# A change to a kernel

A Trainium2 kernel in raw Bass. Each change is traced through the code before it is run; then its result is given, and at the end why.

## The inputs

The reference program's inputs, by name, type and shape:

~~~text
x: float32 [32, 64, 512]
ctx_1024: float32 [32, 64, 128]
g_xattn: float32 [1]
g_ffn: float32 [1]
L0_xattn_Wq: float32 [64, 64]
L0_xattn_Wk: float32 [64, 64]
L0_xattn_Wv: float32 [64, 64]
L0_xattn_Wskip: float32 [64, 64]
L0_ffn_up: float32 [16, 32, 128]
L0_ffn_down: float32 [16, 128, 32]
L0_ffn_perm: int32 [512]
~~~

## The kernel

This version passes the check below.

~~~python
from contextlib import ExitStack
import concourse.bass as bass
from concourse import mybir
from concourse.alu_op_type import AluOpType as ALU
ACT = mybir.ActivationFunctionType
AX = mybir.AxisListType
F32 = mybir.dt.float32
F32R = mybir.dt.float32r
I32 = mybir.dt.int32
U32 = mybir.dt.uint32
EPS = 1e-5
def build_block(nc, x_head, x_rest, ctx, perm, gates, wq, wk, wv_t, wskip_t, up, down, out):
    P = 128
    N, HEAD_ROWS = x_head.shape
    ROWS = HEAD_ROWS + x_rest.shape[1]
    M = ctx.shape[1]
    C = wq.shape[0]
    HEADS, MH, DH = down.shape
    NT = N // P
    UNITS = HEADS // 2
    PAIRS = ROWS // P
    CH = 512
    CHUNKS = ROWS // CH
    PPC = CH // P
    HPT = P // DH
    PARTS = 3
    K_UP = PARTS * DH
    LATE = 2
    UNSTAGED = 6
    WARM_UP = 8
    SCALE = 1.0 / float(C) ** 0.5
    es = ExitStack()
    def sb(name, shape, dt=F32):
        return es.enter_context(nc.sbuf_tensor(name, shape, dt))
    def sem(name):
        return es.enter_context(nc.semaphore(name))
    with es:
        xt = sb("xt", [P, NT, ROWS])
        x_rows = sb("x_rows", [P, 4, N])
        stack_pairs = PAIRS - LATE
        with ExitStack() as below:
            def sb_below(name, shape):
                return below.enter_context(nc.sbuf_tensor(name, shape, F32))
            raw_floats = HPT * NT * MH + 7 * C
            sb_below("stack_head", [P, HPT * stack_pairs * N - raw_floats])
            up_raw = sb_below("up_raw", [K_UP, HPT, NT * MH])
            wv_raw = sb_below("wv_raw", [P, 2, C])
            ws_raw = sb_below("ws_raw", [P, 2, C])
            wk_sb = sb_below("wk_sb", [C, 2, C])
            wq_sb = sb_below("wq_sb", [C, C])
        stack = sb("stack", [P, HPT, stack_pairs, N], F32R)
        with ExitStack() as below:
            probs = [sb_below(f"probs{h}", [P, 4, M]) for h in range(2)]
            pn = [sb_below(f"pn{h}", [P, 4, M]) for h in range(2)]
            probs_t = [sb_below(f"probs_t{s}", [P, 2, NT, P]) for s in range(2)]
        late = sb("late", [P, HPT, LATE, N], F32R)
        x_stage = sb("x_stage", [P, 2, N])
        ctx_stage = [sb(f"ctx_stage{s}", [P, M]) for s in range(2)]
        xn_both = sb("xn", [P, 2, N])
        xn = [xn_both[:, s, :] for s in range(2)]
        x1 = [sb(f"x1_{s}", [P, N]) for s in range(2)]
        xn2 = sb("xn2", [P, N])
        kq = [sb(f"kq{s}", [P, 2, M]) for s in range(2)]
        vt = [sb(f"vt{s}", [P, 2, C]) for s in range(2)]
        high = [sb(f"high{s}", [P, NT, P], F32R) for s in range(2)]
        low = [sb(f"low{s}", [P, NT, P], F32R) for s in range(2)]
        neg_max = [sb(f"neg_max{h}", [P, 4]) for h in range(2)]
        sums = [sb(f"sums{h}", [P, 4]) for h in range(2)]
        inv_sum = [sb(f"inv_sum{h}", [P, 4]) for h in range(2)]
        bn1 = sb("bn1", [P, 6])
        bn2 = sb("bn2", [P, 6])
        stats1 = [sb(f"stats1_{s}", [P, 2]) for s in range(2)]
        stats2 = [sb(f"stats2_{s}", [P, 2]) for s in range(2)]
        var1 = sb("var1", [P, 1])
        var2 = sb("var2", [P, 1])
        rstd1 = [sb(f"rstd1_{s}", [P, 1]) for s in range(2)]
        rstd2 = [sb(f"rstd2_{s}", [P, 1]) for s in range(2)]
        minus_half = sb("minus_half", [P, 1])
        minus_one = sb("minus_one", [P, 1])
        eps = sb("eps", [P, 1])
        neg_mean2 = [sb(f"neg_mean2_{s}", [P, 1]) for s in range(2)]
        ident = sb("ident", [P, P])
        perm_sb = sb("perm_sb", [P, NT], I32)
        out_index = sb("out_index", [P, CHUNKS, NT], I32)
        gates_sb = sb("gates_sb", [P, 2])
        tanh_g = sb("tanh_g", [P, 2])
        wkq = sb("wkq", [P, 2, C])
        wv_sb = sb("wv_sb", [P, 2 * C])
        ws_sb = sb("ws_sb", [P, 2 * C])
        up_w = sb("up_w", [K_UP, HPT, NT * MH], F32R)
        down_sb = sb("down_sb", [P, HEADS, DH])
        hidden = [x_stage[:, :, :], x_rows[:, 0:2, :], xn_both[:, :, :], x_rows[:, 2:4, :]]
        wide = [es.enter_context(nc.psum_tensor(f"wide{b}", [P, 2, 512], F32)) for b in range(4)]
        (score_0, score_1), (kqv_bank, probs_t_0), (probs_t_1, x1_bank), (x_bank, xn2_bank) = \
            [[w[:, b, :] for b in range(2)] for w in wide]
        score_bank, probs_t_bank = [score_0, score_1], [probs_t_0, probs_t_1]
        def up_banks(c, u):
            if isinstance(c, int) and c == 0:
                return wide[u % 2]
            return wide[(0, 1, 3)[u % 3]]
        down_bank = [probs_t_1, x1_bank]
        s_perm = sem("perm_loaded")
        s_wkq = sem("wkq_loaded")
        s_gates = sem("gates_loaded")
        s_wvs = sem("wv_wskip_loaded")
        s_up = sem("up_loaded")
        s_down = sem("down_loaded")
        s_zero = sem("dve_zeroed")
        s_ident = sem("identity_made")
        s_half = sem("constants_set")
        s_index = sem("index_made")
        s_tanh = sem("tanh_made")
        s_wkq_mm = sem("wkq_multiplied")
        s_wkq_sb = sem("wkq_ready")
        s_wvs_sb = sem("wv_wskip_ready")
        s_up_high = sem("up_high_ready")
        s_up_low = sem("up_low_ready")
        s_down_sb = sem("down_ready")
        s_head = [sem(f"x_head_gathered{t}") for t in range(NT)]
        s_rest = sem("x_rest_gathered")
        s_xstage = [sem(f"x_staged{s}") for s in range(2)]
        s_cstage = [sem(f"ctx_staged{s}") for s in range(2)]
        s_t0 = sem("x_transposed")
        s_xevac = sem("x_rows_stored")
        s_bn1a = sem("bn1_done")
        s_st1 = sem("stats1_done")
        s_var1 = sem("var1_done")
        s_rstd1 = sem("rstd1_done")
        s_xn = sem("xn_ready")
        s_kqv = sem("kq_v_multiplied")
        s_kq_sb = sem("kq_stored")
        s_vt_sb = sem("v_stored")
        s_score = sem("scores_ready")
        s_max = sem("max_ready")
        s_exp = sem("exp_done")
        s_inv = sem("inv_sum_ready")
        s_pn = sem("probs_normalised")
        s_pt = sem("probs_transposed")
        s_pt_sb = [sem(f"probs_t_stored{h}") for h in range(2)]
        s_skip = sem("skip_done")
        s_att = sem("attention_done")
        s_x1 = sem("x1_ready")
        s_bn2a = sem("bn2_done")
        s_st2 = sem("stats2_done")
        s_var2 = sem("var2_done")
        s_neg = sem("neg_mean2_ready")
        s_rstd2 = sem("rstd2_ready")
        s_xn2 = sem("xn2_ready")
        s_x1t = sem("x1_transposed")
        s_x1t_sb = sem("x1_t_stored")
        s_xn2t = sem("xn2_transposed")
        s_high = sem("high_ready")
        s_low = sem("low_ready")
        s_stack = [sem(f"stacked{s}") for s in range(2)]
        s_upmm = sem("up_multiplied")
        s_gelu = sem("gelu_done")
        s_downmm = sem("down_multiplied")
        s_res = sem("result_ready")
        s_out = sem("result_stored")
        block = es.enter_context(nc.Block())
        def pipeline(engine, step, end):
            for i in range(-2, 4):
                step(i, i % 4)
            with engine.Fori(1, PAIRS // 4 - 1) as k:
                for slot in range(4):
                    step(4 * k + slot, slot)
            for i in range(PAIRS - 4, end):
                step(i, i % 4)
        def in_place(i):
            return not isinstance(i, int) or i not in (0, 1)
        def has(q):
            return not isinstance(q, int) or 0 <= q < PAIRS
        def past(q, least):
            return not isinstance(q, int) or q >= least
        def pair_rows(q):
            return bass.ds(q * P, P)
        def staged(q, s, first=0):
            return 8 * (q - s - first) + 16
        def store_probs_t(engine, copy, q, s, h):
            if has(q):
                engine.wait_ge(s_pt, 2 * q + h + 1)
                if past(q, 2):
                    engine.wait_ge(s_att, q - 1)
                copy(probs_t[s][:, :, 2 * h:2 * h + 2, :].rearrange("m b t n -> m b (t n)"),
                     probs_t_bank[h].rearrange("m (b n) -> m b n", b=2)).then_inc(s_pt_sb[h], 1)
        def store_x1_t(engine, copy, q):
            if has(q):
                engine.wait_ge(s_x1t, q + 1)
                copy(xt[:, :, pair_rows(q)], x_bank.rearrange("p (t r) -> p t r", t=NT)).then_inc(s_x1t_sb, 1)
        def store_high(engine, copy, q, s):
            if has(q):
                engine.wait_ge(s_xn2t, q + 1)
                if past(q, 2):
                    engine.wait_ge(s_stack[s], PARTS * 8 * (q - s))
                copy(high[s][:, :, :], xn2_bank.rearrange("p (t r) -> p t r", t=NT)).then_inc(s_high, 1)
        @block.sync
        def _(sp):
            sp.dma_start(perm_sb[:, :], perm).then_inc(s_perm, 16)
            sp.dma_start(wq_sb[:, :], wq).then_inc(s_wkq, 16)
            sp.dma_start(gates_sb[:, :], gates.to_broadcast([P, 2])).then_inc(s_gates, 16)
            def stage_x(q, s):
                if has(q) and past(q, UNSTAGED):
                    if past(q, UNSTAGED + 2):
                        sp.wait_ge(s_t0, q - 1)
                    sp.wait_ge(s_rest, 16 * NT)
                    sp.dma_start(x_stage[:, s, :].rearrange("n (t r) -> n t r", t=NT), xt[:, :, pair_rows(q)])\
                      .then_inc(s_xstage[s], 16)
            def stage_ctx(q, s):
                if has(q):
                    if past(q, 2):
                        sp.wait_ge(s_kqv, q - 1)
                    sp.dma_start(ctx_stage[s][:, :], ctx[pair_rows(q), :]).then_inc(s_cstage[s], 16)
            def step(i, slot):
                s = slot % 2
                stage_ctx(i + 2, s)
                if isinstance(i, int) and i == -2:
                    for b in range(2):
                        half = slice(b * C, (b + 1) * C)
                        sp.dma_start(wv_raw[half, b, :], wv_t).then_inc(s_wvs, 16)
                        sp.dma_start(ws_raw[half, b, :], wskip_t).then_inc(s_wvs, 16)
                if isinstance(i, int) and i == -1:
                    for part in range(PARTS):
                        sp.dma_start(up_raw[part * DH:(part + 1) * DH, :, :], up)\
                          .then_inc(s_up, 16)
                if isinstance(i, int) and i == 1:
                    sp.dma_start(down_sb[:, :, :], down.rearrange("h m d -> m h d")).then_inc(s_down, 16)
                if has(i - 3):
                    q, o = i - 3, 1 - s
                    sp.wait_ge(s_low, q + 1)
                    if isinstance(q, int) and q == PAIRS - LATE:
                        sp.wait_ge(s_att, PAIRS)
                    for part, src in enumerate((high, low, high)):
                        group = slice(part * DH, (part + 1) * DH)
                        if isinstance(q, int) and q >= PAIRS - LATE:
                            to = late[group, :, q - (PAIRS - LATE), :]
                        else:
                            to = stack[group, :, bass.ds(q, 1), :].rearrange("p g a n -> p g (a n)")
                        sp.dma_start(to.bitcast(F32), src[o][:, :, :].rearrange("p t r -> p (t r)").bitcast(F32))\
                          .then_inc(s_stack[o], 16)
                stage_x(i + 4, s)
            pipeline(sp, step, PAIRS + 3)
        @block.gpsimd
        def _(pool):
            pool.memset(ident[:, :], 0.0).then_inc(s_ident, 1)
            pool.memset(minus_half[:, :], -0.5).then_inc(s_half, 1)
            pool.memset(minus_one[:, :], -1.0).then_inc(s_half, 1)
            pool.memset(eps[:, :], EPS).then_inc(s_half, 1)
            pool.wait_ge(s_ident, 1)
            pool.affine_select(out=ident[:, :], in_=ident[:, :], compare_op=ALU.not_equal, fill=1.0,
                               base=0, pattern=[[-1, P]], channel_multiplier=1).then_inc(s_ident, 1)
            pool.wait_ge(s_perm, 16)
            for t in range(NT):
                pool.indirect_dma_start(
                    xt[:, t, 0:HEAD_ROWS], None, x_head,
                    bass.IndirectOffsetOnAxis(ap=perm_sb[:, t:t + 1].bitcast(U32), axis=0)).then_inc(s_head[t], 16)
            def gather_rest(t):
                pool.indirect_dma_start(
                    xt[:, t, HEAD_ROWS:ROWS], None, x_rest,
                    bass.IndirectOffsetOnAxis(ap=perm_sb[:, t:t + 1].bitcast(U32), axis=0)).then_inc(s_rest, 16)
            pool.wait_ge(s_half, 3)
            def rstd(var, stats, to, done_var, done, q):
                pool.tensor_tensor(var[:, :], stats[:, 1:2], eps[:, :], ALU.add).then_inc(done_var, 1)
                pool.wait_ge(done_var, q + 1)
                pool.tensor_tensor(to[:, :], var[:, :], minus_half[:, :], ALU.pow).then_inc(done, 1)
            def normalise(q, h):
                if has(q):
                    pool.wait_ge(s_inv, 2 * q + h + 1)
                    if past(q, 1):
                        pool.wait_ge(s_pt, 2 * q + h - 1)
                    pool.tensor_tensor(pn[h][:, :, :], probs[h][:, :, :],
                                       inv_sum[h][:, :].unsqueeze(2).to_broadcast([P, 4, M]),
                                       ALU.mult).then_inc(s_pn, 1)
            def step(i, slot):
                s = slot % 2
                if has(i - 2):
                    q = i - 2
                    pool.wait_ge(s_st2, q + 1)
                    if past(q, 1):
                        pool.wait_ge(s_xn2t, q)
                    pool.tensor_tensor(neg_mean2[s][:, :], stats2[s][:, 0:1], minus_one[:, :], ALU.mult).then_inc(s_neg, 1)
                    rstd(var2, stats2[s], rstd2[s], s_var2, s_rstd2, q)
                    pool.wait_ge(s_half, 3)
                    pool.wait_ge(s_rstd2, q + 1)
                    pool.wait_ge(s_neg, q + 1)
                    pool.tensor_scalar(xn2[:, :].rearrange("p (t d g) -> p t g d", t=NT, g=HPT),
                                       x1[s][:, :].rearrange("p (t g d) -> p t g d", t=NT, g=HPT), neg_mean2[s][:, 0:1], rstd2[s][:, 0:1],
                                       ALU.add, ALU.mult).then_inc(s_xn2, 1)
                if has(i + 1):
                    q, o = i + 1, 1 - s
                    pool.wait_ge(s_st1, q + 1)
                    rstd(var1, stats1[o], rstd1[o], s_var1, s_rstd1, q)
                if isinstance(i, int) and i == -1:
                    gather_rest(0)
                    gather_rest(1)
                if isinstance(i, int) and i == 0:
                    gather_rest(2)
                normalise(i, 0)
                normalise(i, 1)
                if isinstance(i, int) and i == 0:
                    gather_rest(3)
            pipeline(pool, step, PAIRS + 2)
            pool.wait_ge(s_index, CHUNKS)
            for c in range(CHUNKS):
                for t in range(NT):
                    tile = c * NT + t
                    pool.wait_ge(s_res, tile + 1)
                    pool.indirect_dma_start(
                        out, bass.IndirectOffsetOnAxis(ap=out_index[:, c, t:t + 1].bitcast(U32), axis=0),
                        xt[:, t, c * CH:(c + 1) * CH], None).then_inc(s_out, 16)
            pool.wait_ge(s_out, 16 * CHUNKS * NT)
        @block.tensor
        def _(pe):
            pe.wait_ge(s_ident, 2)
            pe.wait_ge(s_wkq, 48)
            pe.matmul(kqv_bank[:, 0:C], wk_sb[:, :, :].rearrange("o b c -> o (b c)"), wq_sb[:, :],
                      start=True, stop=True).then_inc(s_wkq_mm, 1)
            def warm(count):
                for _ in range(count):
                    pe.matmul(xn2_bank[:, 0:P], ident[:, :], ident[:, :], start=True, stop=True)
            warm(WARM_UP)
            def transposes(to, of, cols=P):
                for t in range(NT):
                    last = pe.transpose(to[:, t * P:(t + 1) * P], of(t), ident[:, :])
                return last
            def scores(q, s, h):
                if has(q):
                    if h == 0:
                        if not past(q, 1):
                            pe.wait_ge(s_zero, 1)
                        pe.wait_ge(s_xn, q + 1)
                        pe.wait_ge(s_kq_sb, 2 * q + 2)
                    if past(q, 1):
                        pe.wait_ge(s_exp, 2 * q + h - 1)
                    for j in range(2):
                        t = 2 * h + j
                        last = pe.matmul(score_bank[h][:, j * 2 * M:(j + 1) * 2 * M], xn[s][:, t * P:(t + 1) * P],
                                         kq[s][:, :, :].rearrange("c b m -> c (b m)"), start=True, stop=True)
                    last.then_inc(s_score, 1)
            def probs_transposes(q, h):
                if has(q):
                    pe.wait_ge(s_pn, 2 * q + h + 1)
                    if past(q, 1):
                        pe.wait_ge(s_pt_sb[h], q)
                    for j in range(2):
                        for b in range(2):
                            at = (2 * b + j) * P
                            last = pe.transpose(probs_t_bank[h][:, at:at + P], pn[h][:, 2 * j + b, :], ident[:, :])
                    last.then_inc(s_pt, 1)
            def x_transposes(q, s):
                if has(q):
                    if past(q, 4):
                        pe.wait_ge(s_x1t_sb, q - 3)
                    elif past(q, 1):
                        pe.wait_ge(s_xevac, q)
                    if past(q, UNSTAGED):
                        pe.wait_ge(s_xstage[s], staged(q, s, UNSTAGED))
                        transposes(x_bank, lambda t: x_stage[:, s, t * P:(t + 1) * P]).then_inc(s_t0, 1)
                    else:
                        if q == PPC:
                            pe.wait_ge(s_rest, 16 * NT)
                        for t in range(NT):
                            if q == 0:
                                pe.wait_ge(s_head[t], 16)
                            last = pe.transpose(x_bank[:, t * P:(t + 1) * P], xt[:, t, q * P:(q + 1) * P], ident[:, :])
                        last.then_inc(s_t0, 1)
            def kq_and_v(q, s):
                if has(q):
                    pe.wait_ge(s_cstage[s], staged(q, s))
                    if past(q, 1):
                        pe.wait_ge(s_kq_sb, 2 * q)
                        pe.wait_ge(s_vt_sb, q)
                    else:
                        pe.wait_ge(s_wkq_sb, 2)
                        pe.wait_ge(s_wvs_sb, 2)
                    pe.matmul(kqv_bank[:, 0:M], wkq[:, :, :].rearrange("c b e -> c (b e)"), ctx_stage[s][:, :],
                              start=True, stop=True)
                    pe.matmul(kqv_bank[:, M:M + 2 * C], ctx_stage[s][:, :], wv_sb[:, :],
                              start=True, stop=True).then_inc(s_kqv, 1)
            def skip(q, s):
                if has(q):
                    if past(q, 1):
                        pe.wait_ge(s_x1, q)
                    pe.matmul(x1_bank, ws_sb[:, :], xn[s], start=True, stop=False,
                              skip_group_check=True).then_inc(s_skip, 1)
            def attention(q, s):
                if has(q):
                    pe.wait_ge(s_vt_sb, q + 1)
                    pe.wait_ge(s_pt_sb[0], q + 1)
                    pe.wait_ge(s_pt_sb[1], q + 1)
                    for b in range(2):
                        last = pe.matmul(x1_bank[b * C:(b + 1) * C, :], vt[s][:, b, :],
                                         probs_t[s][:, b, :, :].rearrange("m t n -> m (t n)"),
                                         start=False, stop=True, skip_group_check=True)
                    last.then_inc(s_att, 1)
            def x1_transposes(q, s):
                if has(q):
                    pe.wait_ge(s_x1, q + 1)
                    if has(q + 3):
                        pe.wait_ge(s_xevac, q + 4)
                    else:
                        pe.wait_ge(s_x1t_sb, q)
                    transposes(x_bank, lambda t: x1[s][:, t * P:(t + 1) * P]).then_inc(s_x1t, 1)
            def xn2_transposes(q):
                if has(q):
                    pe.wait_ge(s_xn2, q + 1)
                    if past(q, 1):
                        pe.wait_ge(s_low, q)
                    transposes(xn2_bank, lambda t: xn2[:, t * P:(t + 1) * P]).then_inc(s_xn2t, 1)
            def step(i, slot):
                s, o = slot % 2, (slot + 1) % 2
                scores(i, s, 0)
                probs_transposes(i - 1, 0)
                scores(i, s, 1)
                x1_transposes(i - 2, s)
                probs_transposes(i - 1, 1)
                if not isinstance(i, int) or i != 0:
                    kq_and_v(i + 1, o)
                skip(i - 1, o)
                attention(i - 1, o)
                if in_place(i):
                    x_transposes(i + 2, s)
                xn2_transposes(i - 2)
                if isinstance(i, int) and i == -1:
                    kq_and_v(1, 1)
                    x_transposes(2, 0)
                    warm(WARM_UP // 4)
                if isinstance(i, int) and i == 0:
                    x_transposes(3, 1)
            pipeline(pe, step, PAIRS)
            def up_unit(c, u):
                t, j = u // 2, u % 2
                if not isinstance(c, int) or c > 0 or u >= 2:
                    back = 2 if u < 2 or isinstance(c, int) and c == 0 else 3
                    pe.wait_ge(s_gelu, c * UNITS + u + 1 - back)
                for e in range(2):
                    g = 2 * j + e
                    w = up_w[:, g, t * MH:(t + 1) * MH]
                    rows = slice(t * P, (t + 1) * P)
                    if isinstance(c, int) and c == CHUNKS - 1:
                        last = pe.matmul(up_banks(c, u)[:, e, 0:LATE * P], w,
                                         stack[0:K_UP, g, PAIRS - 2 * LATE:PAIRS - LATE, rows], start=True, stop=True)
                        last = pe.matmul(up_banks(c, u)[:, e, LATE * P:CH], w, late[0:K_UP, g, :, rows],
                                         start=True, stop=True)
                    else:
                        last = pe.matmul(up_banks(c, u)[:, e, :], w, stack[0:K_UP, g, bass.ds(c * PPC, PPC), rows],
                                         start=True, stop=True)
                last.then_inc(s_upmm, 1)
            def down_tile(c, t):
                pe.wait_ge(s_gelu, c * UNITS + 2 * t + 2)
                if not isinstance(c, int) or c > 0 or t >= 2:
                    pe.wait_ge(s_res, c * NT + t - 1)
                for g in range(HPT):
                    last = pe.matmul(down_bank[t % 2][g * DH:(g + 1) * DH, :], down_sb[:, t * HPT + g, :],
                                     hidden[(2 * t + g // 2) % 4][:, g % 2, :],
                                     start=True, stop=True, skip_group_check=True)
                last.then_inc(s_downmm, 1)
            def stacked(c):
                for s in range(2):
                    pe.wait_ge(s_stack[s], (c + 1) * (PPC // 2 * PARTS * 16))
            def chunk(c):
                last = isinstance(c, int) and c + 1 == CHUNKS
                for t in range(NT):
                    if t + 1 < NT:
                        up_unit(c, 2 * t + 3)
                    if t + 2 < NT:
                        up_unit(c, 2 * t + 4)
                    if t + 1 == NT and not last:
                        up_unit(c + 1, 1)
                    down_tile(c, t)
                    if t + 2 == NT and not last:
                        stacked(c + 1)
                        up_unit(c + 1, 0)
                if not last:
                    up_unit(c + 1, 2)
            a, z = PAIRS - 2, PAIRS - 1
            probs_transposes(z, 0)
            pe.wait_ge(s_up_low, HPT)
            stacked(0)
            pe.wait_ge(s_exp, 2 * PAIRS)
            up_unit(0, 0)
            x1_transposes(a, a % 2)
            probs_transposes(z, 1)
            pe.wait_ge(s_vt_sb, PAIRS)
            pe.wait_ge(s_pt_sb[0], PAIRS)
            up_unit(0, 1)
            skip(z, z % 2)
            up_unit(0, 2)
            attention(z, z % 2)
            up_unit(0, 3)
            pe.wait_ge(s_down_sb, 1)
            down_tile(0, 0)
            up_unit(0, 4)
            xn2_transposes(a)
            x1_transposes(z, z % 2)
            up_unit(0, 5)
            down_tile(0, 1)
            up_unit(0, 6)
            up_unit(0, 7)
            xn2_transposes(z)
            down_tile(0, 2)
            stacked(1)
            up_unit(1, 0)
            up_unit(1, 1)
            down_tile(0, 3)
            pe.wait_ge(s_x1t_sb, PAIRS)
            pe.wait_ge(s_low, PAIRS)
            up_unit(1, 2)
            with pe.Fori(1, CHUNKS - 2) as c:
                chunk(c)
            chunk(CHUNKS - 2)
            chunk(CHUNKS - 1)
        @block.scalar
        def _(act):
            for b in range(2):
                act.dma_start(wk_sb[:, b, :], wk).then_inc(s_wkq, 16)
            act.wait_ge(s_gates, 16)
            act.activation(tanh_g[:, :], gates_sb[:, :], ACT.Tanh).then_inc(s_tanh, 1)
            act.wait_ge(s_wkq_mm, 1)
            act.activation(wkq[0:C, 0, :], kqv_bank[0:C, 0:C], ACT.Copy, scale=SCALE).then_inc(s_wkq_sb, 1)
            act.activation(wkq[C:P, 1, :], kqv_bank[C:P, 0:C], ACT.Copy, scale=SCALE).then_inc(s_wkq_sb, 1)
            def exps(q, h):
                if has(q):
                    act.wait_ge(s_max, 2 * q + h + 1)
                    if past(q, 1):
                        act.wait_ge(s_pn, 2 * q + h - 1)
                    for g in range(4):
                        last = act.activation(probs[h][:, g, :], score_bank[h][:, g * M:(g + 1) * M], ACT.Exp,
                                              bias=neg_max[h][:, g:g + 1], accum_out=sums[h][:, g:g + 1])
                    last.then_inc(s_exp, 1)
            def store_kq(q, s):
                if has(q):
                    act.wait_ge(s_kqv, q + 1)
                    if past(q, 2):
                        act.wait_ge(s_score, 2 * q - 2)
                    for b in range(2):
                        half = slice(b * C, (b + 1) * C)
                        act.activation(kq[s][half, b, :], kqv_bank[half, 0:M], ACT.Copy).then_inc(s_kq_sb, 1)
            def store_v(q, s):
                if has(q):
                    if past(q, 2):
                        act.wait_ge(s_att, q - 1)
                    act.activation(vt[s][:, :, :].rearrange("m b c -> m (b c)"), kqv_bank[:, M:M + 2 * C], ACT.Copy)\
                       .then_inc(s_vt_sb, 1)
            def store_x(q, slot):
                if has(q):
                    act.wait_ge(s_t0, q + 1)
                    if past(q, 4):
                        act.wait_ge(s_x1, q - 3)
                    act.activation(x_rows[:, slot, :], x_bank, ACT.Copy).then_inc(s_xevac, 1)
            def copy(to, of):
                return act.activation(to, of, ACT.Copy)
            def step(i, slot):
                s, o = slot % 2, (slot + 1) % 2
                exps(i, 0)
                store_probs_t(act, copy, i - 1, o, 1)
                if not isinstance(i, int) or i != 0:
                    store_kq(i + 1, o)
                store_x1_t(act, copy, i - 2)
                exps(i, 1)
                if not isinstance(i, int) or i != 0:
                    store_v(i + 1, o)
                if in_place(i):
                    store_x(i + 2, (slot + 2) % 4)
                if isinstance(i, int) and i == -1:
                    store_kq(1, 1)
                    store_v(1, 1)
                    store_x(2, 2)
                    act.wait_ge(s_up, 16 * PARTS)
                    act.activation(up_w[:, :, :], up_raw[:, :, :], ACT.Copy).then_inc(s_up_high, 1)
                if isinstance(i, int) and i == 0:
                    store_x(3, 3)
                store_high(act, copy, i - 2, s)
            pipeline(act, step, PAIRS)
            def gelus(c):
                for u in range(UNITS):
                    act.wait_ge(s_upmm, c * UNITS + u + 1)
                    if not isinstance(c, int) or u >= 4:
                        act.wait_ge(s_downmm, c * NT + u // 2 - 1)
                    elif u == 1:
                        act.wait_ge(s_x1, PAIRS - 2)
                    elif u == 2:
                        act.wait_ge(s_skip, PAIRS)
                    elif u == 3:
                        act.wait_ge(s_x1, PAIRS)
                    act.activation(hidden[u % 4], up_banks(c, u)[:, :, :], ACT.Gelu).then_inc(s_gelu, 1)
            gelus(0)
            with act.Fori(1, CHUNKS) as c:
                gelus(c)
        @block.vector
        def _(dve):
            dve.memset(kq[0][0:C, 1, :], 0.0)
            dve.memset(kq[0][C:P, 0, :], 0.0)
            dve.memset(kq[1][0:C, 1, :], 0.0)
            dve.memset(kq[1][C:P, 0, :], 0.0)
            for w in (wkq, wv_raw, ws_raw):
                dve.memset(w[0:C, 1, :], 0.0)
                last = dve.memset(w[C:P, 0, :], 0.0)
            last.then_inc(s_zero, 1)
            dve.wait_ge(s_zero, 1)
            dve.wait_ge(s_tanh, 1)
            dve.wait_ge(s_wvs, 64)
            for to, w in ((wv_sb, wv_raw), (ws_sb, ws_raw)):
                dve.tensor_scalar(to[:, :], w[:, :, :].rearrange("p b c -> p (b c)"), tanh_g[:, 0:1], None, ALU.mult)\
                   .then_inc(s_wvs_sb, 1)
            dve.wait_ge(s_perm, 16)
            for c in range(CHUNKS):
                dve.tensor_scalar(out_index[:, c, :], perm_sb[:, :], float(c * N), None, ALU.add)\
                   .then_inc(s_index, 1)
            def maxima(q, h):
                if has(q):
                    dve.wait_ge(s_score, 2 * q + h + 1)
                    dve.tensor_reduce(neg_max[h][:, :], score_bank[h].rearrange("n (g m) -> n g m", g=4),
                                      AX.X, ALU.max, negate=True).then_inc(s_max, 1)
            def inverses(q, h):
                if has(q):
                    dve.wait_ge(s_exp, 2 * q + h + 1)
                    dve.reciprocal(inv_sum[h][:, :], sums[h][:, :]).then_inc(s_inv, 1)
            def aggregate(bn, stats, done_bn, done, q):
                if has(q):
                    dve.wait_ge(s_zero, 1)
                    dve.wait_ge(done_bn, q + 1)
                    dve.bn_aggr(stats[:, :], bn[:, :]).then_inc(done, 1)
            def x_stats(q, slot):
                if has(q):
                    dve.wait_ge(s_xevac, q + 1)
                    if past(q, 1):
                        dve.wait_ge(s_st1, q)
                    if past(q, 2):
                        dve.wait_ge(s_xn, q - 1)
                    dve.bn_stats(bn1[:, :], x_rows[:, slot, :]).then_inc(s_bn1a, 1)
            def layernorm(q, slot):
                if has(q):
                    s = slot % 2
                    dve.wait_ge(s_rstd1, q + 1)
                    if past(q, 2):
                        dve.wait_ge(s_skip, q - 1)
                    dve.tensor_scalar(xn[s], x_rows[:, slot, :], stats1[s][:, 0:1], rstd1[s][:, 0:1],
                                      ALU.subtract, ALU.mult).then_inc(s_xn, 1)
            def residual(q, slot):
                if has(q):
                    dve.wait_ge(s_att, q + 1)
                    if past(q, 2):
                        dve.wait_ge(s_x1t, q - 1)
                        dve.wait_ge(s_xn2, q - 1)
                    dve.tensor_tensor(x1[slot % 2][:, :], x_rows[:, slot, :], x1_bank, ALU.add).then_inc(s_x1, 1)
            def x1_stats(q, s):
                if has(q):
                    dve.wait_ge(s_x1, q + 1)
                    if past(q, 1):
                        dve.wait_ge(s_st2, q)
                    dve.bn_stats(bn2[:, :], x1[s][:, :]).then_inc(s_bn2a, 1)
            def store_low(q, s):
                if has(q):
                    dve.wait_ge(s_high, q + 1)
                    dve.tensor_tensor(low[s][:, :, :], xn2_bank.rearrange("p (t r) -> p t r", t=NT),
                                      high[s][:, :, :].bitcast(F32), ALU.subtract).then_inc(s_low, 1)
            def up_low(g):
                last_copy = slice((PARTS - 1) * DH, K_UP)
                dve.wait_ge(s_up_high, 1)
                dve.tensor_tensor(up_w[last_copy, g, :], up_raw[last_copy, g, :],
                                  up_w[last_copy, g, :].bitcast(F32), ALU.subtract).then_inc(s_up_low, 1)
            def step(i, slot):
                s, o = slot % 2, (slot + 1) % 2
                if isinstance(i, int) and i == 0:
                    x_stats(1, 1)
                    aggregate(bn1, stats1[1], s_bn1a, s_st1, 1)
                    maxima(0, 0)
                    layernorm(1, 1)
                    maxima(0, 1)
                    inverses(0, 0)
                    up_low(0)
                    up_low(1)
                    inverses(0, 1)
                    up_low(2)
                    return
                x1_stats(i - 2, s)
                maxima(i, 0)
                aggregate(bn2, stats2[s], s_bn2a, s_st2, i - 2)
                x_stats(i + 1, (slot + 1) % 4)
                aggregate(bn1, stats1[o], s_bn1a, s_st1, i + 1)
                store_low(i - 3, o)
                store_probs_t(dve, dve.tensor_copy, i - 1, o, 0)
                maxima(i, 1)
                inverses(i, 0)
                if isinstance(i, int) and i == 1:
                    up_low(3)
                layernorm(i + 1, (slot + 1) % 4)
                residual(i - 1, (slot - 1) % 4)
                inverses(i, 1)
                if isinstance(i, int) and i == PAIRS - 4:
                    dve.wait_ge(s_down, 16)
                    dve.tensor_scalar(down_sb[:, :, :], down_sb[:, :, :], tanh_g[:, 1:2], None, ALU.mult)\
                       .then_inc(s_down_sb, 1)
            pipeline(dve, step, PAIRS)
            def result(c, t):
                dve.wait_ge(s_downmm, c * NT + t + 1)
                tile = xt[:, t:t + 1, bass.ds(c * CH, CH)]
                dve.tensor_tensor(tile, down_bank[t % 2].rearrange("p (a r) -> p a r", a=1), tile, ALU.add)\
                   .then_inc(s_res, 1)
            a, z = PAIRS - 2, PAIRS - 1
            store_probs_t(dve, dve.tensor_copy, z, z % 2, 0)
            x1_stats(a, a % 2)
            store_x1_t(dve, dve.tensor_copy, a)
            aggregate(bn2, stats2[a % 2], s_bn2a, s_st2, a)
            store_probs_t(dve, dve.tensor_copy, z, z % 2, 1)
            store_low(a - 1, z % 2)
            residual(z, z % 4)
            x1_stats(z, z % 2)
            dve.wait_ge(s_x1t_sb, PPC)
            result(0, 0)
            aggregate(bn2, stats2[z % 2], s_bn2a, s_st2, z)
            store_high(dve, dve.tensor_copy, a, a % 2)
            store_x1_t(dve, dve.tensor_copy, z)
            store_low(a, a % 2)
            result(0, 1)
            store_high(dve, dve.tensor_copy, z, z % 2)
            store_low(z, z % 2)
            result(0, 2)
            result(0, 3)
            dve.wait_ge(s_x1t_sb, PAIRS)
            with dve.Fori(1, CHUNKS) as c:
                for t in range(NT):
                    result(c, t)
def kernel(x, ctx_1024, g_xattn, g_ffn, L0_xattn_Wq, L0_xattn_Wk, L0_xattn_Wv, L0_xattn_Wskip,
           L0_ffn_up, L0_ffn_down, L0_ffn_perm):
    import numpy as np
    from concourse import bacc
    from concourse.bass_utils import run_bass_kernel_spmd
    batches, channels, n = x.shape
    rows = batches * channels
    head = 512
    dh, mh = L0_ffn_up.shape[1:]
    xt = np.asarray(x).reshape(rows, n).T
    ins = {
        "x_head": xt[:, :head],
        "x_rest": xt[:, head:],
        "ctx": np.asarray(ctx_1024).reshape(rows, -1),
        "perm": np.asarray(L0_ffn_perm).astype(np.int32).reshape(n // 128, 128).T,
        "gates": np.concatenate([np.asarray(g_xattn), np.asarray(g_ffn)]).reshape(1, 2),
        "wq": L0_xattn_Wq,
        "wk": L0_xattn_Wk,
        "wv_t": np.asarray(L0_xattn_Wv).T,
        "wskip_t": np.asarray(L0_xattn_Wskip).T,
        "up": np.asarray(L0_ffn_up).reshape(n // 128, 128 // dh, dh, mh)\
            .transpose(2, 1, 0, 3).reshape(dh, 128 // dh, -1),
        "down": L0_ffn_down,
    }
    nc = bacc.Bacc("TRN2", target_bir_lowering=False, num_devices=1)
    arrays, args = {}, {}
    for name, a in ins.items():
        a = np.ascontiguousarray(a)
        arrays[f"in_{name}"] = a
        args[name] = nc.dram_tensor(f"in_{name}", a.shape, mybir.dt.from_np(a.dtype), kind="ExternalInput").ap()
    chunk = 512
    out = nc.dram_tensor("out_0", (rows // chunk * n, chunk), F32, kind="ExternalOutput").ap()
    build_block(nc, out=out, **args)
    r = run_bass_kernel_spmd(nc, [arrays], core_ids=[0])
    y = r.results[0]["out_0"].reshape(rows // chunk, n, chunk)
    return np.ascontiguousarray(y.transpose(0, 2, 1)).reshape(batches, channels, n)
~~~

## The check

Each version is built for the chip and then run in the instruction-level simulator with its race detector on. The run must end, and the outputs must be finite and agree with the reference within bounds. A version can fail by a data race, a semaphore race, a deadlock, NaN or inf, wrong values, a read of memory that it has not written, or a refusal by the build. The simulator fills memory that was never written with NaN and refuses most reads of bytes that still belong to an earlier tile.

## Change 1, to the kernel above

~~~diff
--- before.py
+++ after.py
@@ -22,6 +22,7 @@
     CH = 512
     CHUNKS = ROWS // CH
     PPC = CH // P
+    LAST_TILE = CHUNKS * NT - 1
     HPT = P // DH
     PARTS = 3
     K_UP = PARTS * DH
@@ -168,6 +169,8 @@
                 step(i, i % 4)
         def in_place(i):
             return not isinstance(i, int) or i not in (0, 1)
+        def half_rows(part):
+            return slice(part * CH // 2, (part + 1) * CH // 2)
         def has(q):
             return not isinstance(q, int) or 0 <= q < PAIRS
         def past(q, least):
@@ -300,14 +303,19 @@
                     gather_rest(3)
             pipeline(pool, step, PAIRS + 2)
             pool.wait_ge(s_index, CHUNKS)
+            def scatter(c, t, cols):
+                pool.indirect_dma_start(
+                    out[:, cols], bass.IndirectOffsetOnAxis(ap=out_index[:, c, t:t + 1].bitcast(U32), axis=0),
+                    xt[:, t, c * CH + cols.start:c * CH + cols.stop], None).then_inc(s_out, 16)
             for c in range(CHUNKS):
                 for t in range(NT):
-                    tile = c * NT + t
-                    pool.wait_ge(s_res, tile + 1)
-                    pool.indirect_dma_start(
-                        out, bass.IndirectOffsetOnAxis(ap=out_index[:, c, t:t + 1].bitcast(U32), axis=0),
-                        xt[:, t, c * CH:(c + 1) * CH], None).then_inc(s_out, 16)
-            pool.wait_ge(s_out, 16 * CHUNKS * NT)
+                    if c * NT + t < LAST_TILE:
+                        pool.wait_ge(s_res, c * NT + t + 1)
+                        scatter(c, t, slice(0, CH))
+            for part in range(2):
+                pool.wait_ge(s_res, LAST_TILE + part + 1)
+                scatter(CHUNKS - 1, NT - 1, half_rows(part))
+            pool.wait_ge(s_out, 16 * (CHUNKS * NT + 1))
         @block.tensor
         def _(pe):
             pe.wait_ge(s_ident, 2)
@@ -446,14 +454,21 @@
                                          start=True, stop=True)
                 last.then_inc(s_upmm, 1)
             def down_tile(c, t):
-                pe.wait_ge(s_gelu, c * UNITS + 2 * t + 2)
+                halved = isinstance(c, int) and c * NT + t == LAST_TILE
+                if not halved:
+                    pe.wait_ge(s_gelu, c * UNITS + 2 * t + 2)
                 if not isinstance(c, int) or c > 0 or t >= 2:
                     pe.wait_ge(s_res, c * NT + t - 1)
-                for g in range(HPT):
-                    last = pe.matmul(down_bank[t % 2][g * DH:(g + 1) * DH, :], down_sb[:, t * HPT + g, :],
-                                     hidden[(2 * t + g // 2) % 4][:, g % 2, :],
-                                     start=True, stop=True, skip_group_check=True)
-                last.then_inc(s_downmm, 1)
+                for part in range(2 if halved else 1):
+                    rows = slice(0, CH)
+                    if halved:
+                        rows = half_rows(part)
+                        pe.wait_ge(s_gelu, c * UNITS + 2 * t + 2 * (part + 1))
+                    for g in range(HPT):
+                        last = pe.matmul(down_bank[t % 2][g * DH:(g + 1) * DH, rows], down_sb[:, t * HPT + g, :],
+                                         hidden[(2 * t + g // 2) % 4][:, g % 2, rows],
+                                         start=True, stop=True, skip_group_check=True)
+                    last.then_inc(s_downmm, 1)
             def stacked(c):
                 for s in range(2):
                     pe.wait_ge(s_stack[s], (c + 1) * (PPC // 2 * PARTS * 16))
@@ -571,8 +586,8 @@
                     store_x(3, 3)
                 store_high(act, copy, i - 2, s)
             pipeline(act, step, PAIRS)
-            def gelus(c):
-                for u in range(UNITS):
+            def gelus(c, units=UNITS):
+                for u in range(units):
                     act.wait_ge(s_upmm, c * UNITS + u + 1)
                     if not isinstance(c, int) or u >= 4:
                         act.wait_ge(s_downmm, c * NT + u // 2 - 1)
@@ -584,8 +599,16 @@
                         act.wait_ge(s_x1, PAIRS)
                     act.activation(hidden[u % 4], up_banks(c, u)[:, :, :], ACT.Gelu).then_inc(s_gelu, 1)
             gelus(0)
-            with act.Fori(1, CHUNKS) as c:
+            with act.Fori(1, CHUNKS - 1) as c:
                 gelus(c)
+            gelus(CHUNKS - 1, UNITS - 2)
+            for part in range(2):
+                for u in (UNITS - 2, UNITS - 1):
+                    if part == 0:
+                        act.wait_ge(s_upmm, (CHUNKS - 1) * UNITS + u + 1)
+                        act.wait_ge(s_downmm, LAST_TILE - 1)
+                    act.activation(hidden[u % 4][:, :, half_rows(part)],
+                                   up_banks(CHUNKS - 1, u)[:, :, half_rows(part)], ACT.Gelu).then_inc(s_gelu, 1)
         @block.vector
         def _(dve):
             dve.memset(kq[0][0:C, 1, :], 0.0)
@@ -718,9 +741,16 @@
             result(0, 2)
             result(0, 3)
             dve.wait_ge(s_x1t_sb, PAIRS)
-            with dve.Fori(1, CHUNKS) as c:
+            with dve.Fori(1, CHUNKS - 1) as c:
                 for t in range(NT):
                     result(c, t)
+            for t in range(NT - 1):
+                result(CHUNKS - 1, t)
+            for part in range(2):
+                dve.wait_ge(s_downmm, LAST_TILE + part + 1)
+                rows = half_rows(part)
+                tile = xt[:, NT - 1, (CHUNKS - 1) * CH + rows.start:(CHUNKS - 1) * CH + rows.stop]
+                dve.tensor_tensor(tile, down_bank[(NT - 1) % 2][:, rows], tile, ALU.add).then_inc(s_res, 1)
 def kernel(x, ctx_1024, g_xattn, g_ffn, L0_xattn_Wq, L0_xattn_Wk, L0_xattn_Wv, L0_xattn_Wskip,
            L0_ffn_up, L0_ffn_down, L0_ffn_perm):
     import numpy as np
~~~

### Trace

1. Hunks in order.
 - Constants: `LAST_TILE = CHUNKS * NT - 1`.
 - Helper: `half_rows(part)` gives columns 0:256 or 256:512.
 - Pool tail: `scatter` takes a column slice of `out`. The last tile goes out in two halves on `s_res` and `s_out`.
 - `down_tile`: the last tile becomes two groups of matmuls over column halves of `down_bank[t % 2]`, with waits on `s_gelu` and two increments of `s_downmm`.
 - `gelus`: gains `units`.
 - ACT tail: the loop ends one chunk earlier, then six whole units and four half units touch `hidden` and `up_banks`.
 - DVE tail: the loop ends one chunk earlier, then three whole results and two half results touch `xt`, `down_bank` and `s_res`.

2. Sizes. A bank of 512 fp32 columns holds NT transposes of 128 columns, so NT = 4. `K_UP = PARTS * DH` fits 128 partitions and the heads fill four column groups: DH = 32, HPT = 4, K_UP = 96. Four groups times four tiles give HEADS = 16 and UNITS = 8. Let c be CHUNKS - 1. Then LAST_TILE = 4c + 3.

3. `s_gelu` on the last chunk. ACT has made 8c increments before it. `gelus(CHUNKS - 1, UNITS - 2)` brings the count to 8c + 6. The part 0 halves of units 6 and 7 bring it to 8c + 8, and the part 1 halves to 8c + 10. In `down_tile(c, 3)`, part 0 waits for `c * UNITS + 2 * t + 2` = 8c + 8, and part 1 waits for 8c + 10. Both values are reached, and one in-order engine makes every increment. The wait means what it should.

4. ACT waits. For units 0 to 3 of chunk c the integer `c` changes the branch: `not isinstance(c, int) or u >= 4` is now false, so `elif u == 1: act.wait_ge(s_x1, PAIRS - 2)` and its siblings are taken. Is the guard on reuse of `hidden[u]` lost? In the loop form, u = 0 and 1 wait for `s_downmm` ≥ 4c - 1, and u = 2 and 3 wait for ≥ 4c. `hidden[0]` was last read by `down_tile(c-1, 2)`, completion 4c - 1. `hidden[2]` and `hidden[3]` were last read by `down_tile(c-1, 3)`, completion 4c. Those direct waits are gone. The surviving wait is `s_upmm` ≥ 8c + u + 1.

5. Does the PE order cover that? In `chunk(c-1)`, t = 2 issues `up_unit(c-1, 7)`, `down_tile(c-1, 2)`, then `up_unit(c, 0)`. At t = 3 it issues `up_unit(c, 1)`, `down_tile(c-1, 3)`, then `up_unit(c, 2)`; `up_unit(c, 3)` follows in the next chunk. The Trainium skill's TensorE page says that matmuls start and complete in program order. `s_upmm` for unit 0 therefore comes after `down_tile(c-1, 2)` has finished, which covers `hidden[0]`. Unit 1 comes after it too, which covers `hidden[1]`. Units 2 and 3 come after `down_tile(c-1, 3)`, which covers `hidden[2]` and `hidden[3]`. The data is safe through that completion order, though the direct semaphore is gone.

6. Units 4 and 5 wait for `s_downmm` ≥ 4c + 1, which frees `hidden[0]` and `hidden[1]` after tile 0. The half units 6 and 7 wait at part 0 for `LAST_TILE - 1` = 4c + 2, after tile 1, the last reader of `hidden[2]` and `hidden[3]`. `s_upmm` is met for each. Part 1 follows in the same ACT queue. It writes columns 256:512 of `hidden[2]` and `hidden[3]` while PE reads 0:256 of them, so the SBUF bytes are disjoint.

7. The up banks read by the half GELUs: unit 6 has `(0, 1, 3)[0]` = `wide[0]`, unit 7 has `wide[1]`. After unit 7 of the last chunk PE issues no more up units. The down tiles write only `probs_t_1` and `x1_bank`, which are `wide[2]`. No engine meets ACT there.

8. The down bank for the last tile. `down_bank[3 % 2]` is `x1_bank`. The first wait is `s_res` ≥ 4c + 2, so DVE has finished tile 1, the previous occupant. Part 0 then writes columns 0:256 on all four quadrants and raises `s_downmm` to 4c + 4. DVE waits `LAST_TILE + part + 1` = 4c + 4 and issues
 `dve.tensor_tensor(tile, down_bank[(NT - 1) % 2][:, rows], tile, ALU.add)`
 reading `x1_bank` 0:256 on 128 partitions.

9. What holds PE's part 1 back from this read? Its only wait inside the loop is `pe.wait_ge(s_gelu, ...)` = 8c + 10, from ACT. ACT's part 1 waits for neither `s_res` nor the later `s_downmm`. PE may thus write columns 256:512 of `x1_bank` while DVE reads 0:256 of the same bank, in the same quadrants. The bytes are disjoint, but the Trainium skill's PSUM page says a TensorE write and a VectorE read in one bank × quadrant collide even on disjoint columns, and that the guard must be by bank. No wait on `s_res` ≥ 4c + 4 precedes part 1.

10. Is the overlap only theoretical? ACT goes straight from the part 0 to the part 1 halves, while PE still has the four part 0 matmuls to run. Part 1 is likely to be ready near the moment part 0 ends, which is also when DVE starts its read. The overlap is plausible in time and unordered in any case. Before the change, two tiles alternated banks and `pe.wait_ge(s_res, c * NT + t - 1)` guarded each bank.

11. DVE and Pool counts. Results of chunk c raise `s_res` to 4c + 3, then 4c + 4 and 4c + 5. Pool waits for LAST_TILE + 1 = 4c + 4 and then 4c + 5. Scatter completions number LAST_TILE + 2 = CHUNKS·NT + 1, matching `16 * (CHUNKS * NT + 1)`. Half results read one PSUM input and one SBUF input, fp32, which is legal.

12. The scatter operand. `out[:, cols]` for part 1 has a column offset of 256 and a row pitch of 512 against a width of 256. Whether the builder takes the row factor from the pitch or from the shape, and whether it accepts an offset on the indexed side, is not in the printed lines; the Trainium skill does not say. The kernel elsewhere indexes only whole DRAM tensors (`x_head`, `x_rest`, `out`), so a refusal or wrong rows stays possible.

13. Weighing. Semaphore totals agree, and the dropped ACT waits are covered by PE completion order. The fault established from the code is in steps 8 and 9: PE's second half writes `x1_bank` with nothing ordering it against DVE's read of the first half. The sliced indirect target is a lesser, unproved risk. The forecast is a PSUM bank conflict between TensorE and VectorE in the last tile.

Verdict before the run: it fails with a data race (chance of passing: 22 in 100).

### Result

The version was refused by the build.

~~~text
AssertionError: indirect_dma_start: the indexed AP [[512, 2048], [1, 256]] (in_ when in_offset is given, out when out_offset is given) must be contiguous. The chip reads each indexed row at base + index * (product of the sizes after the offset axis) and ignores the AP's strides. Index a contiguous view instead, for example flatten the tensor and multiply the indices by the real row stride.
  line 786, in kernel: build_block(nc, out=out, **args)
  line 245, in build_block: @block.gpsimd
  line 317, in _: scatter(CHUNKS - 1, NT - 1, half_rows(part))
  line 307, in scatter: pool.indirect_dma_start(
~~~

## Trying a fix

The message refuses the indexed AP [[512, 2048], [1, 256]]: 2048 rows, each 256 wide, at pitch 512. The change's `out[:, cols]` makes it for `half_rows(part)`; line 317 is the half scatter. Step 12 left this open. The chip steps each index by the size after the offset axis, here 256, not 512. Index r would land at half its row's address, and a column offset cannot mend that. Full-width scatters are contiguous. The repair needs a contiguous view, `out` as 4096 rows of 256, with indices 2r + part, made by the vector engine beside `out_index` and counted on `s_index`. Steps 8 and 9 also hold: part 1 writes `x1_bank` unordered against the vector read. Putting part 1 in the other down bank, after `s_res` reaches LAST_TILE, keeps the overlap.

~~~diff
--- before.py
+++ after.py
@@ -84,4 +84,5 @@
         perm_sb = sb("perm_sb", [P, NT], I32)
         out_index = sb("out_index", [P, CHUNKS, NT], I32)
+        half_index = sb("half_index", [P, 2], I32)
         gates_sb = sb("gates_sb", [P, 2])
         tanh_g = sb("tanh_g", [P, 2])
@@ -303,8 +304,9 @@
                     gather_rest(3)
             pipeline(pool, step, PAIRS + 2)
-            pool.wait_ge(s_index, CHUNKS)
-            def scatter(c, t, cols):
+            pool.wait_ge(s_index, CHUNKS + 2)
+            out_halves = out.rearrange("r (k w) -> (r k) w", k=2)
+            def scatter(to, index, c, t, cols):
                 pool.indirect_dma_start(
-                    out[:, cols], bass.IndirectOffsetOnAxis(ap=out_index[:, c, t:t + 1].bitcast(U32), axis=0),
+                    to, bass.IndirectOffsetOnAxis(ap=index.bitcast(U32), axis=0),
                     xt[:, t, c * CH + cols.start:c * CH + cols.stop], None).then_inc(s_out, 16)
             for c in range(CHUNKS):
@@ -312,8 +314,8 @@
                     if c * NT + t < LAST_TILE:
                         pool.wait_ge(s_res, c * NT + t + 1)
-                        scatter(c, t, slice(0, CH))
+                        scatter(out, out_index[:, c, t:t + 1], c, t, slice(0, CH))
             for part in range(2):
                 pool.wait_ge(s_res, LAST_TILE + part + 1)
-                scatter(CHUNKS - 1, NT - 1, half_rows(part))
+                scatter(out_halves, half_index[:, part:part + 1], CHUNKS - 1, NT - 1, half_rows(part))
             pool.wait_ge(s_out, 16 * (CHUNKS * NT + 1))
         @block.tensor
@@ -465,6 +467,7 @@
                         rows = half_rows(part)
                         pe.wait_ge(s_gelu, c * UNITS + 2 * t + 2 * (part + 1))
+                        pe.wait_ge(s_res, LAST_TILE - 1 + part)
                     for g in range(HPT):
-                        last = pe.matmul(down_bank[t % 2][g * DH:(g + 1) * DH, rows], down_sb[:, t * HPT + g, :],
+                        last = pe.matmul(down_bank[(t + part) % 2][g * DH:(g + 1) * DH, rows], down_sb[:, t * HPT + g, :],
                                          hidden[(2 * t + g // 2) % 4][:, g % 2, rows],
                                          start=True, stop=True, skip_group_check=True)
@@ -630,4 +633,7 @@
                 dve.tensor_scalar(out_index[:, c, :], perm_sb[:, :], float(c * N), None, ALU.add)\
                    .then_inc(s_index, 1)
+            for part in range(2):
+                dve.tensor_scalar(half_index[:, part:part + 1], perm_sb[:, NT - 1:NT], 2.0,
+                                  float(2 * (CHUNKS - 1) * N + part), ALU.mult, ALU.add).then_inc(s_index, 1)
             def maxima(q, h):
                 if has(q):
@@ -751,5 +757,5 @@
                 rows = half_rows(part)
                 tile = xt[:, NT - 1, (CHUNKS - 1) * CH + rows.start:(CHUNKS - 1) * CH + rows.stop]
-                dve.tensor_tensor(tile, down_bank[(NT - 1) % 2][:, rows], tile, ALU.add).then_inc(s_res, 1)
+                dve.tensor_tensor(tile, down_bank[(NT - 1 + part) % 2][:, rows], tile, ALU.add).then_inc(s_res, 1)
 def kernel(x, ctx_1024, g_xattn, g_ffn, L0_xattn_Wq, L0_xattn_Wk, L0_xattn_Wv, L0_xattn_Wskip,
            L0_ffn_up, L0_ffn_down, L0_ffn_perm):
~~~

The split view has pitch 256 equal to its width, so the indexed AP is contiguous, and the indices stay below 4096, exact in fp32. `s_index` now ends at CHUNKS + 2, which Pool awaits. Part 1 waits for tile 2's result, already independent of part 1, so no cycle arises. The remaining risks are 8 more bytes per partition in a nearly full SBUF, and the direct `hidden` waits that the change dropped. Both look modest. Chance of passing: 84 in 100.

The patched version passed the check.

The run confirms the contiguous view and its doubled indices; the patched version was not run on a chip. The patch cures the refused addressing and keeps the two half scatters. The bank change was not tested alone, so the pass does not prove it. It makes part 1's matmuls wait for tile 2's result, and for part 0 the added `s_res` wait repeats the earlier one. The other indirect DMAs index whole tensors.

## Why change 1 failed

The deciding rule comes from the message: the chip reaches an indexed row by the product of the sizes after the offset axis, not by the stride, so the indexed side must be contiguous. Before the change the scatters indexed the whole of `out`, whose row size equals its pitch, so the two measures agreed.

The second fault has its own rule, from the Trainium skill's PSUM page: a guard goes by bank × quadrant, even where the columns are disjoint. Before the change, each down tile had one group of matmuls, held back by `s_res` until the bank's previous result was done.

On a chip. The build refuses this version, so no program exists and nothing reaches a chip.

The trace in hindsight. The forecast went wrong at step 13, after step 12 stopped short. Step 12 found the operand but left open "Whether the builder takes the row factor from the pitch or from the shape", and step 13 called it "a lesser, unproved risk". The printed code hints at the hazard, though it does not state the rule: `IndirectOffsetOnAxis` is given only an index and an axis, and every passing use indexes a whole tensor whose row size equals its pitch. A build refusal also precedes any race, which the ranking ignored.

Steps 8 and 9 name a second fault that holds by the code and the PSUM page, but no run showed it: the build stopped first. The patched version removes it by sending part 1 to `down_bank[(t + part) % 2]`, which is `probs_t_1`, once `s_res` has reached 15, so tile 2's result has left that bank. The semaphore counts in steps 3 to 6 and 11 recount correctly.

To carry over. When a change slices or rearranges the indexed side of an indirect DMA, check that the view is contiguous. In particular, compare the product of the sizes after the offset axis with the real row stride; if they differ, the view is not contiguous and the build refuses it.
